# A change to a kernel

A Trainium2 kernel in raw Bass. Each change is traced through the code before it is run; then its result is given, and at the end why.

## The inputs

The reference program's inputs, by name, type and shape:

~~~text
x: float32 [8, 128, 256]
ctx_512: float32 [8, 128, 64]
g_xattn: float32 [2]
g_ffn: float32 [2]
L0_ffn_w_gate_up: float32 [1408, 256]
L0_ffn_w_down: float32 [256, 704]
L1_xattn_Wq: float32 [2048, 256]
L1_xattn_w_kc_q: float32 [16, 128, 192]
L1_xattn_w_kc_kv: float32 [16, 128, 64]
L1_xattn_W_qr: float32 [16, 192, 64]
L1_xattn_W_kr: float32 [16, 64, 64]
L1_xattn_Wo: float32 [256, 2048]
L1_ffn_w_up_q: int32 [1024, 256]
L1_ffn_w_up_scale: float32 [1024, 4]
L1_ffn_b_up: float32 [1024]
L1_ffn_w_up_lora_a: float32 [256, 16]
L1_ffn_w_up_lora_b: float32 [16, 1024]
L1_ffn_w_down_q: int32 [256, 1024]
L1_ffn_w_down_scale: float32 [256, 16]
L1_ffn_b_down: float32 [256]
L1_ffn_w_down_lora_a: float32 [1024, 16]
L1_ffn_w_down_lora_b: float32 [16, 256]
~~~

## The kernel

This version passes the check below. Parts that the changes do not touch are left out, as marked.

~~~python
from contextlib import ExitStack
import concourse.bass as bass
import numpy as np
from concourse import mybir
ACT = mybir.ActivationFunctionType
ALU = mybir.AluOpType
X = mybir.AxisListType.X
F32 = mybir.dt.float32
BF16 = mybir.dt.bfloat16
I32 = mybir.dt.int32
P = 128
NB, S, D = 8, 128, 256
DC = D // P
CTX = 64
# ... lines 15 to 30 left out
H1, DCQ, R = 16, 192, 64
HP = H1 // 2
QT = 4
PT2 = HP // QT
# ... lines 35 to 41 left out
def stacked_ffn_attention_kernel(nc, x, ctx_kv, g_xattn, g_ffn, w1, w2, wq, kcq, kckv, wqr_t, wkr_t, wo_t,
                                 upq_t, ups_t, b_up, up_a_t, up_b, dnq_t, dns_t, b_dn, dn_a_t, dn_b,
                                 ident_in, cosq, sinq, cosk, sink, out):
    with ExitStack() as stack:
        def sb(name, shape, dt=F32):
            return stack.enter_context(nc.sbuf_tensor(name, shape, dt))
# ... lines 48 to 52 left out
        PB = [psum("PB0"), psum("PB1")]
        PAb = [t[:, :].bitcast(BF16) for t in PA]
        PBb = [t[:, :].bitcast(BF16) for t in PB]
        ident = sb("ident", [P, P])
# ... lines 57 to 62 left out
        tx = sb("tx", [P, 2])
        tf = sb("tf", [P, 2])
        ck = sb("ck", [P, CTX])
        sk = sb("sk", [P, CTX])
        W1T = sb("W1T", [P, DC, FO], BF16)
        w1s_b = sb("w1s_b", [P, FO])
        W2T = sb("W2T", [P, IC, D], BF16)
        w2s_b = sb("w2s_b", [P, D])
        WC = sb("WC", [P, DC, HP * CW])
        M = sb("M", [P, 2, HP, 4, 64])
        N2 = sb("N2", [P, HP, D])
        WU = sb("WU", [P, DC, FH])
        WD = sb("WD", [P, HC, D])
        b3 = sb("b3", [P, FH + D], BF16)
        arena = sb("arena", [P, 9216 + 7168 + 8192 + 1920])
        used = [0]
        def take(words):
            used[0] += words
            return arena[:, used[0] - words:used[0]]
        area1 = take(9216)
        QC = [area1[:, i * 768:(i + 1) * 768] for i in (0, 1)]
        QS = [area1[:, i * 768:(i + 1) * 768] for i in (2, 3)]
# ... lines 85 to 91 stand in the diff
        w1q = area1[:, 2816:4224].bitcast(BF16).rearrange("p (c d) -> p c d", c=OC)
        w2_in = area1[:, 4224:5632].rearrange("p (c d) -> p c d", c=2)
        w2q = area1[:, 5632:6336].bitcast(BF16).rearrange("p (c d) -> p c d", c=2)
        diag = area1[:, 6336:8000].rearrange("p (c d) -> p c d", c=OC + 2)
        area0 = take(7168)
        PT = area0[:, 0:4096].rearrange("p (k c) -> p k c", k=KP)
        OT = area0[:, 4096:5120].rearrange("p (k c) -> p k c", k=2)
        early = [area0[:, 4096 + i * D:4096 + (i + 1) * D].rearrange("p (h d) -> p h d", d=HD) for i in range(2)]
# ... lines 100 to 105 left out
        def share():
            late[0] += D
            return fold[0][:, late[0] - D:late[0]]
        at0, x1, xh2, xqm, dn0, x2, xh3, x3, xh4, yo = (share() for _ in range(10))
        cq, sq = fold[0][:, 3072:3072 + CW], fold[0][:, 3072 + CW:3072 + 2 * CW]
        late_parts = [t.rearrange("p (h d) -> p h d", d=HD) for t in (at0, xh2)]
# ... lines 112 to 117 left out
        b_in = small[0:3, 0:FH + D]
        bs = small[0:3, FH + D:].bitcast(BF16)
        b_part = sb("b_part", [3, FH + D], BF16)
        lu_a = small[32:32 + LR, 0:D]
        lu_b = small[32:32 + LR, D:D + FH]
        ld_a = small[64:64 + LR, 0:FH]
        ld_b = small[64:64 + LR, FH:FH + D]
        x0 = sb("x0", [P, D])
        xr = sb("xr", [P, D])
        ctx0 = sb("ctx0", [P, CTX])
# ... lines 128 to 135 left out
        mr2 = sb("mr2", [P, HQ])
        nm0 = sb("nm0", [P, 2, 3, KP * G], BF16)
        mT0 = sb("mT0", [3 * HQ, P], BF16)
        rs0 = sb("rs0", [P, 2, G, 4])
        qx = sb("qx", [P, 4])
        qh = sb("qh", [P, 3])
# ... lines 142 to 150 stand in the diff
        st = [sb(f"st{n}", [P, 7]) for n in range(4)]
        mv = [sb(f"mv{n}", [P, 2]) for n in range(4)]
        rv = [sb(f"rv{n}", [P, 5]) for n in range(4)]
        def many(name, n):
            return [sem(f"{name}{i}") for i in range(n)]
        l_ident, l_const, l_w1, l_w2, l_small = sem("l_ident"), sem("l_const"), sem("l_w1"), sem("l_w2"), sem("l_small")
        l_heads, l_rope, l_out, l_up, l_dn = many("l_heads", 4), sem("l_rope"), many("l_out", 2), sem("l_up"), sem("l_dn")
        l_x0, l_xr, l_sines, l_tables, l_ctx0, l_ctx1, l_mrow0, stored = (sem("l_x0"), sem("l_xr"), sem("l_sines"), sem("l_tables"), sem("l_ctx0"), sem("l_ctx1"), sem("l_mrow0"),
                                                          sem("stored"))
        pool_setup, dve_setup, gates_ready = sem("pool_setup"), sem("dve_setup"), sem("gates_ready")
        w1q_ready, w2q_ready, diag_ready = sem("w1q_ready"), sem("w2q_ready"), sem("diag_ready")
        ffn0_full, ffn0_taken = sem("ffn0_full"), sem("ffn0_taken")
        fold_full, fold_taken, fold_lora = many("fold_full", 2), many("fold_taken", 2), sem("fold_lora")
        lora_added, down_dequantised, bias_link = sem("lora_added"), sem("down_dequantised"), sem("bias_link")
        ln_ve, ln_pow = many("ln_ve", 4), many("ln_pow", 4)
        dve_link = sem("dve_link")
        sq_ready = sem("sq_ready")
        k_part, sk_ready, v_ready = many("k_part", 4), sem("sk_ready"), sem("v_ready")
        qT_full, kT_full, qst_ready, kst_ready = sem("qT_full"), sem("kT_full"), sem("qst_ready"), sem("kst_ready")
        s0_full, max0_done = many("s0_full", KP), many("max0_done", KP)
        nm0_ready, mT0_full, mT0_ready = sem("nm0_ready"), sem("mT0_full"), sem("mT0_ready")
        s0T_full, exp0_done = many("s0T_full", KP), many("exp0_done", KP)
        pv0_full, ot_ready, oT_full = sem("pv0_full"), sem("ot_ready"), sem("oT_full")
        x1_ready = sem("x1_ready")
        xq_ready = sem("xq_ready")
        xqT_full, xqT_ready, gate_full, up_full = sem("xqT_full"), sem("xqT_ready"), sem("gate_full"), sem("up_full")
        gs_ready, us_ready, th_ready = sem("gs_ready"), sem("us_ready"), sem("th_ready")
        hq_ready = sem("hq_ready")
        hqT_full, hqT_ready, dn0_full = many("hqT_full", 2), many("hqT_ready", 2), sem("dn0_full")
        dn0_ready, x2_ready = sem("dn0_ready"), sem("x2_ready")
        kr_part, kr_ready, xh3_ready = many("kr_part", 2), sem("kr_ready"), sem("xh3_ready")
        xT3_full, xT3_ready = sem("xT3_full"), sem("xT3_ready")
# ... lines 183 to 190 stand in the diff
        def schedule(eng, before, step, after):
            before()
            step(0, True, False)
            with eng.Fori(1, NB - 1) as i:
                step(i, True, True)
            step(NB - 1, False, True)
            after()
        def schedule_q(eng, before, step, after):
            before()
            step(0, True, False, True)
            with eng.Fori(1, NB - 2) as i:
                step(i, True, True, True)
            step(NB - 2, True, True, False)
            step(NB - 1, False, True, False)
            after()
        def value(eng, n):
            return n if isinstance(n, int) else eng.snap(n)
        def wait(eng, s, n):
            if not (isinstance(n, int) and n <= 0):
                eng.wait_ge(s, n)
# ... lines 211 to 213 left out
        wqrT, wkrT = fold[0][0:64, 0:HP * CW], fold[0][0:64, HP * CW:HP * CW + H1 * R]
        def out_in(c):
            a = area1[:, 4096 + c * 2560:4096 + (c + 1) * 2560]
# ... lines 217 to 223 left out
        def _(sp):
            def batch(dram, n):
                return (dram[n] if isinstance(n, int) else dram[bass.ds(n, 1)].rearrange("b s d -> (b s) d"))
            def load(dst, dram, n, s, *used):
                for u in used:
                    wait(sp, u, value(sp, n))
                sp.dma_start(dst[:], batch(dram, n)).then_inc(s, 16)
            def maxima0(n):
                wait(sp, mT0_ready, value(sp, n + 1))
                for e in range(2):
                    sp.dma_start(Qst[64 * e + KROWS:64 * e + MROWS, :, :], mT0[48 * e:48 * e + 48, :]).then_inc(l_mrow0, 16)
            def store(n):
                wait(sp, y_ready, value(sp, n + 2))
# ... lines 237 to 244 left out
            def before():
                load(x0, x, 0, l_x0)
                load(ctx0, ctx_kv, 0, l_ctx0)
                sp.dma_start(ident[:], ident_in).then_inc(l_ident, 16)
# ... lines 249 to 264 left out
                sp.dma_start(b_in[:, FH:FH + D], b_dn.partition_broadcast(3)).then_inc(l_small, 16)
# ... lines 266 to 272 left out
                for blk in range(D // BLK):
# ... lines 274 to 292 left out
            def step(i, a, f, q):
                if a:
                    load(xr, x, i + 1, l_xr, x1_ready)
# ... lines 296 to 304 left out
            schedule_q(sp, before, step, lambda: store(NB - 1))
            sp.wait_ge(stored, 16 * (NB + 1))
        @block.gpsimd
        def _(pool):
            nc.gpsimd.memset(ones_b[:], 1.0).then_inc(pool_setup, 1)
            nc.gpsimd.memset(onesf[:], 1.0).then_inc(pool_setup, 1)
            nc.gpsimd.memset(neghalf[:], -0.5).then_inc(pool_setup, 1)
            nc.gpsimd.memset(Sq[:, :, KROWS:64], 0.0).then_inc(pool_setup, 1)
            nc.gpsimd.memset(Sk[:, :, MROWS:64], 0.0).then_inc(pool_setup, 1)
# ... lines 314 to 320 stand in the diff
            slots = Sk[:, :, 0:KROWS].rearrange("p k (a b d) -> p k a b d", a=2, b=3)
            cv = ctx0[:].rearrange("p (k d) -> p k d", d=HD)
            twice = [P, KV, 2, HD]
            one = onesf[:, 0:KV * HD].rearrange("p (k d) -> p k d", d=HD)
            one2 = onesf[:].rearrange("p (k b d) -> p k b d", b=2, d=HD)
            def keys0(n):
                t, v = value(pool, n), value(pool, n + 1)
                wait(pool, l_ctx0, value(pool, 16 * n + 16))
                wait(pool, kT_full, t)
                nc.gpsimd.tensor_tensor(slots[:, :, :, 0, :], cv.unsqueeze(2).broadcast_to(twice), one2, ALU.mult).then_inc(k_part[0], 1)
                nc.gpsimd.tensor_tensor(slots[:, :, 1, 2, :], cv, one, ALU.mult)
# ... lines 332 to 334 left out
                nc.gpsimd.tensor_tensor(slots[:, :, :, 1, :], rk1[:].unsqueeze(2).broadcast_to(twice), one2, ALU.mult).then_inc(k_part[2], 1)
                wait(pool, k_part[2], v)
                nc.gpsimd.tensor_tensor(rk2[:], rk1[:], slots[:, :, 0, 1, :], ALU.subtract).then_inc(k_part[3], 1)
                wait(pool, k_part[3], v)
                nc.gpsimd.tensor_tensor(slots[:, :, 0, 2, :], rk2[:], one, ALU.mult).then_inc(sk_ready, 1)
# ... lines 340 to 345 stand in the diff
                nc.gpsimd.tensor_tensor(kt1[:], ctx1[:], ck[:], ALU.mult).then_inc(kr_part[0], 1)
                nc.gpsimd.tensor_tensor(kt2[:, 0:32], ctx1[:, 32:64], sk[:, 0:32], ALU.mult)
# ... lines 348 to 354 stand in the diff
            def biases():
                n = FH + D
                row, ones3 = b3[0:3, :], onesf[0:3, 0:1].broadcast_to([3, n])
                def one_row(r):
                    return ident[0:3, r:r + 1].broadcast_to([3, n])
                steps = [0]
                def link(ins):
                    steps[0] += 1
                    ins.then_inc(bias_link, 1)
                    pool.wait_ge(bias_link, steps[0])
                pool.wait_ge(l_small, 16 * 6)
                link(nc.gpsimd.tensor_tensor(bs, b_in, ones3, ALU.mult))
                link(nc.gpsimd.tensor_tensor(row, bs, one_row(0), ALU.mult))
                for r in (1, 2):
                    link(nc.gpsimd.tensor_tensor(b_in, b_in, bs, ALU.subtract))
                    link(nc.gpsimd.tensor_tensor(bs, b_in, ones3, ALU.mult))
# ... lines 371 to 377 stand in the diff
                nc.gpsimd.memset(b3[:], 0.0).then_inc(pool_setup, 1)
# ... lines 379 to 385 stand in the diff
                values0(1)
                power(1, 1)
            def step(i, a, f, q):
                u, v, w, x = value(pool, i), value(pool, i + 1), value(pool, i + 2), value(pool, i + 3)
                keys1(i)
                if f:
                    power(3, u)
                power(2, v)
                if q:
# ... lines 395 to 402 stand in the diff
            def gates():
                act.wait_ge(l_const, 16 * 4)
                nc.scalar.activation(tx[:], gx[:], ACT.Tanh).then_inc(gates_ready, 1)
                nc.scalar.activation(tf[:], gf[:], ACT.Tanh).then_inc(gates_ready, 1)
                act.wait_ge(gates_ready, 2)
# ... lines 408 to 412 left out
            def scales0():
                act.wait_ge(w1q_ready, 1)
                act.wait_ge(w2q_ready, 1)
                for k in range(OC + 2):
                    sc = w1c[:, 1, k:k + 1] if k < OC else w2c[:, 1, k - OC:k - OC + 1]
                    nc.scalar.activation(diag[:, k, :], ident[:], ACT.Copy, scale=sc).then_inc(diag_ready, 1)
            def weights0():
# ... lines 420 to 423 left out
                nc.scalar.copy(W2T[:, 0:IC - 1, :], PAb[0][:, 0:(IC - 1) * D].rearrange("p (c d) -> p c d", d=D))
                nc.scalar.copy(W2T[0:ILAST, IC - 1, :], PAb[0][0:ILAST, (IC - 1) * D:IC * D]).then_inc(ffn0_taken, 1)
                act.wait_ge(ffn0_full, 4)
                nc.scalar.copy(w1s_b[:, 0:1024], PA[1][:]).then_inc(ffn0_taken, 1)
                act.wait_ge(ffn0_full, 5)
                nc.scalar.copy(w1s_b[:, 1024:FO], PA[0][:, 0:FO - 1024]).then_inc(ffn0_taken, 1)
# ... lines 430 to 436 stand in the diff
                nc.scalar.copy(dst[:, :, 0, :], src[:, :, 0, :])
                nc.scalar.copy(dst[:, :, 3, :], src[:, :, 3, :])
                nc.scalar.copy(dst[0:64, :, 1, :], src[0:64, :, 1, :])
                nc.scalar.copy(dst[64:128, :, 2, :], src[64:128, :, 2, :]).then_inc(fold_taken[0], 1)
            def fold_out(c):
                act.wait_ge(fold_full[c], 6)
                nc.scalar.copy(N2[:, 4 * c:4 * c + 4, :], PB[c][:].rearrange("p (a d) -> p a d", a=4)).then_inc(fold_taken[c], 1)
# ... lines 444 to 458 left out
            def tokens0(v):
                wait(act, xqT_full, v)
                nc.scalar.activation(xqT, PA[1][:, 0:DC * P].rearrange("p (c s) -> p c s", s=P), ACT.Copy, bias=-MAGIC).then_inc(xqT_ready, 1)
# ... lines 462 to 464 left out
            def hidden0(v):
                wait(act, hqT_full[0], v)
                nc.scalar.activation(hqT[:, 0:4, :], PB[0][:, 0:512].rearrange("p (c s) -> p c s", s=P),
                                     ACT.Copy, bias=-MAGIC).then_inc(hqT_ready[0], 1)
                wait(act, hqT_full[1], v)
                nc.scalar.activation(hqT[:, 4, :], PB[0][:, 512:512 + P], ACT.Copy, bias=-MAGIC)
                nc.scalar.activation(hqT[0:ILAST, 5, :], PB[0][0:ILAST, 512 + P:512 + 2 * P],
                                     ACT.Copy, bias=-MAGIC).then_inc(hqT_ready[1], 1)
# ... lines 473 to 476 left out
                wait(act, qp_full[j], v)
                nc.scalar.copy(qp[:, j * PT2:(j + 1) * PT2, :],
                               PB[(j + 1) % 2][:, 768:1024].rearrange("p (a s) -> p a s", s=P)).then_inc(qp_ready[j], 1)
            def exp1(v, e):
                wait(act, nm1_ready[e], v)
# ... lines 482 to 488 stand in the diff
                nc.scalar.copy(P1T[:, e, :], PB[1 - e][:]).then_inc(pT_ready[e], 1)
# ... lines 490 to 496 stand in the diff
            def relu1(v, half):
                wait(act, up1_full[half], v)
                nc.scalar.activation(h2T[:, 4 * half:4 * half + 4, :],
                                     PB[1][:, 512 * half:512 * half + 512].rearrange("p (c s) -> p c s", s=P),
                                     ACT.Relu).then_inc(h2T_ready[half], 1)
# ... lines 502 to 518 left out
            def step(i, a, f):
                u, v, w = value(act, i), value(act, i + 1), value(act, i + 2)
                tokens0(v)
                if f:
                    contexts1(u, 0)
                tanh0(v)
                if f:
                    contexts1(u, 1)
# ... lines 527 to 554 left out
                probs1(v, 0)
                probs1(v, 1)
            def after():
                contexts1(NB, 0)
                contexts1(NB, 1)
                ffn_tokens1(NB)
                relu1(NB, 0)
                relu1(NB, 1)
            schedule(act, before, step, after)
        @block.vector
        def _(dve):
# ... lines 566 to 570 left out
            def row_scales(w_in, c):
                step_of_setup(nc.vector.tensor_reduce(c[:, 0, :], w_in, X, ALU.max, apply_absolute_value=True))
                step_of_setup(nc.vector.tensor_scalar(c[:, 1, :], c[:, 0, :], 1.0 / QMAX, QEPS, ALU.mult, ALU.max))
                step_of_setup(nc.vector.reciprocal(c[:, 2, :], c[:, 1, :]))
            def quantise(w_in, wq_out, c, n, ready):
                for k in range(n):
                    ins = nc.vector.tensor_scalar(w_in[:, k, :], w_in[:, k, :], c[:, 2, k:k + 1], MAGIC, ALU.mult, ALU.add)
# ... lines 578 to 584 stand in the diff
                nc.vector.tensor_copy(dst[:, :, 0, :], src[:, :, 0, :])
                nc.vector.tensor_copy(dst[:, :, 3, :], src[:, :, 3, :])
                nc.vector.tensor_copy(dst[0:64, :, 1, :], src[0:64, :, 1, :])
                nc.vector.tensor_copy(dst[64:128, :, 2, :], src[64:128, :, 2, :]).then_inc(fold_taken[1], 1)
            def dequantise_up():
                dve.wait_ge(l_up, 16 * 5)
                step_of_setup(nc.vector.scalar_tensor_tensor(WU[:].rearrange("p c h -> p (c h)"), upq, -7.5, ups, ALU.add, ALU.mult))
            def fold_up():
                for c in range(DC):
                    dve.wait_ge(fold_lora, 1 + c)
                    nc.vector.tensor_tensor(WU[:, c, :], WU[:, c, :], PB[c][:], ALU.add).then_inc(lora_added, 1)
            def dequantise_down():
                dve.wait_ge(l_dn, 16 * 3)
                step_of_setup(nc.vector.scalar_tensor_tensor(WD[:].rearrange("p c d -> p (c d)"), dnq, -7.5, dns, ALU.add, ALU.mult))
                nc.vector.memset(yo[:, 2:3], 0.0).then_inc(down_dequantised, 1)
            def fold_down(c):
                dve.wait_ge(fold_lora, 3 + c)
                half = WD[:, 4 * c:4 * c + 4, :].rearrange("p c d -> p (c d)")
                nc.vector.tensor_tensor(half, half, PB[1][:], ALU.add).then_inc(lora_added, 1)
# ... lines 604 to 607 left out
            def link(ins):
                linked[1] += 1
                ins.then_inc(dve_link, 1)
                wait(dve, dve_link, linked[0] + linked[1])
            def statistics(n, src):
                link(nc.vector.bn_stats(st[n][:, 0:6], src))
                nc.vector.memset(st[n][:, 6:7], 0.0)
                link(nc.vector.bn_aggr(mv[n][:], st[n][:, 0:6]))
                nc.vector.tensor_scalar(rv[n][:, 0:1], mv[n][:, 1:2], LN_EPS, None, ALU.add).then_inc(ln_ve[n], 1)
                link(nc.vector.tensor_scalar(rv[n][:, 2:3], mv[n][:, 1:2], LN_EPS, -0.5, ALU.add, ALU.mult))
            def apply(n, v, parts):
                half, y0, a, y1 = rv[n][:, 2:3], rv[n][:, 1:2], rv[n][:, 3:4], rv[n][:, 4:5]
                wait(dve, ln_pow[n], v)
                link(nc.vector.scalar_tensor_tensor(a, y0, half, y0, ALU.mult, ALU.mult))
                link(nc.vector.scalar_tensor_tensor(y1, a, 1.5, y0, ALU.add, ALU.mult))
                for dst, part in parts:
                    ins = nc.vector.tensor_scalar(dst, part, mv[n][:, 0:1], y1, ALU.subtract, ALU.mult)
                return ins
            def normalise(n, v, src, parts):
                statistics(n, src)
                return apply(n, v, parts)
            def minus_parts(m_in, nm, r1, r2, ready):
                link(nc.vector.tensor_scalar(nm(0), m_in, -1.0, None, ALU.mult))
                link(nc.vector.scalar_tensor_tensor(r1, m_in, -1.0, nm(0), ALU.mult, ALU.subtract))
                link(nc.vector.tensor_copy(nm(1), r1))
                link(nc.vector.tensor_tensor(r2, r1, nm(1), ALU.subtract))
                nc.vector.tensor_copy(nm(2), r2).then_inc(ready, 1)
            def scale_of(src, c):
                link(nc.vector.tensor_reduce(c[:, 0:1], src, X, ALU.max, apply_absolute_value=True))
                link(nc.vector.tensor_scalar(c[:, 1:2], c[:, 0:1], 1.0 / QMAX, QEPS, ALU.mult, ALU.max))
                link(nc.vector.reciprocal(c[:, 2:3], c[:, 1:2]))
            linked = [0, 0]
            def queries0(v):
                wait(dve, l_x0, value(dve, 16 * v))
                to, of = xh1[:].rearrange("p (k g e) d -> p e k g d", k=KP, g=G), x0[:].rearrange("p (k e g d) -> p e k g d", k=KP, e=2, g=G)
                link(normalise(0, v, x0[:], [(to[:, e], of[:, e]) for e in range(2)]))
            def query_parts0(v, scratch):
                rq1, rq2 = scratch
                qv = Sq[:, :, 0:KROWS].rearrange("p h (a d) -> p h a d", d=HD)
                wait(dve, qT_full, value(dve, v - 1))
                link(nc.vector.tensor_copy(qv[:, :, 0:3, :], xh1[:].unsqueeze(2).broadcast_to([P, HQ, 3, HD])))
                link(nc.vector.tensor_tensor(rq1, xh1[:], qv[:, :, 0, :], ALU.subtract))
                link(nc.vector.tensor_copy(qv[:, :, 3:5, :], rq1.unsqueeze(2).broadcast_to([P, HQ, 2, HD])))
                link(nc.vector.tensor_tensor(rq2, rq1, qv[:, :, 3, :], ALU.subtract))
# ... lines 652 to 661 left out
            def residual0(v):
                o = PA[0][:].rearrange("p (a g j c) -> p a g j c", a=2, g=G, j=4)
                wait(dve, oT_full, v)
                link(nc.vector.reciprocal(rs0[:], o[:, :, :, :, HD]))
                for a in range(2):
                    ins = nc.vector.tensor_tensor(at0.rearrange("p (a j g d) -> p a j g d", a=2, j=4, g=G)[:, a],
                                                  o[:, a].rearrange("p g j c -> p j g c")[:, :, :, 0:HD],
                                                  rs0[:, a].rearrange("p g j -> p j g").unsqueeze(3).broadcast_to([P, 4, G, HD]),
                                                  ALU.mult)
# ... lines 671 to 679 stand in the diff
            def hidden0(v):
                wait(dve, gate_full, v)
                nc.vector.scalar_tensor_tensor(gs, PA[0][:, 0:FI], qx[:, 1:2], w1s_b[:, 0:FI], ALU.mult, ALU.mult).then_inc(gs_ready, 1)
                wait(dve, up_full, v)
                nc.vector.scalar_tensor_tensor(us, PA[1][:, 0:FI], qx[:, 3:4], w1s_b[:, FI:FO], ALU.mult, ALU.mult).then_inc(us_ready, 1)
                wait(dve, gs_ready, v)
                wait(dve, us_ready, v)
                link(nc.vector.tensor_tensor(gu, gs, us, ALU.mult))
                wait(dve, th_ready, v)
                link(nc.vector.scalar_tensor_tensor(hm, th, 1.0, gu, ALU.add, ALU.mult))
                scale_of(hm, qh)
                nc.vector.tensor_scalar(hqm, hm, qh[:, 2:3], MAGIC, ALU.mult, ALU.add).then_inc(hq_ready, 1)
            def residual1(v, f):
                if f:
                    wait(dve, x3_ready, value(dve, v - 1))
                wait(dve, dn0_full, v)
                nc.vector.scalar_tensor_tensor(dn0, PB[0][:, 0:D], qh[:, 1:2], w2s_b[:], ALU.mult, ALU.mult).then_inc(dn0_ready, 1)
                wait(dve, dn0_ready, v)
                nc.vector.tensor_tensor(x2, x1, dn0, ALU.add).then_inc(x2_ready, 1)
            def tokens1(v):
                wait(dve, x2_ready, v)
                normalise(2, v, x2, [(xh3, x2)]).then_inc(xh3_ready, 1)
            def rope1(v, j, f):
# ... lines 703 to 708 left out
                for dst, table in ((QC[j % 2], cq), (QS[j % 2], sq)):
                    ins = nc.vector.tensor_tensor(pairs(dst), tile, table[:].unsqueeze(1).broadcast_to([P, PT2, CW]), ALU.mult)
                ins.then_inc(qs_ready[j], 1)
            def maxima1(v):
                for e in range(2):
                    r = slice(e * HP, (e + 1) * HP)
                    wait(dve, s1_full[e], v)
                    nc.vector.tensor_reduce(mx1[:, r], PB[1 - e][:].rearrange("p (h s) -> p h s", s=P),
# ... lines 717 to 733 stand in the diff
            def ffn_tokens1(v):
                apply(3, v, [(xh4, x3)]).then_inc(xh4_ready, 1)
            def result(v):
                wait(dve, y_full, v)
                wait(dve, stored, value(dve, 16 * v))
                nc.vector.scalar_tensor_tensor(yo, PA[1][:, 512:512 + D], tf[:, 1:2], x3, ALU.mult, ALU.add).then_inc(y_ready, 1)
            def before():
# ... lines 741 to 743 left out
                step_of_setup(nc.vector.tensor_copy(ident_b[:], ident[:]))
# ... lines 745 to 752 left out
                quantise(w2_in, w2q, w2c, 2, w2q_ready)
                queries0(2)
                query_parts0(2, early)
                dequantise_up()
                fold_rope()
                fold_up()
# ... lines 759 to 776 stand in the diff
                if f:
                    residual2(u)
                    ffn_statistics1(u)
                    ffn_tokens1(u)
                residual1(v, f)
                tokens1(v)
# ... lines 783 to 792 left out
                    maximum0(w, 3)
                    maxima0(w)
                rope1(v, 2, f)
                if q:
                    queries0(x)
                rope1(v, 3, f)
# ... lines 799 to 806 stand in the diff
                if full:
                    assert linked[1] == LINKS
                    linked[0], linked[1] = first + (NB - 3) * LINKS, 0
# ... lines 810 to 817 stand in the diff
                result(NB)
            schedule_q(dve, before, step, after)
        @block.tensor
        def _(pe):
            def mm(out_, lhsT, rhs, start=True, stop=True):
                return nc.tensor.matmul(out_, lhsT, rhs, start=start, stop=stop, skip_group_check=True)
            def fold_heads(hg):
                pe.wait_ge(l_heads[hg], 32)
                a, b = heads_in(hg)
                for c in range(DC):
                    if hg:
                        pe.wait_ge(fold_taken[c], hg)
                    for h in range(4):
                        ins = mm(PB[c][:, h * 256:h * 256 + DCQ], a[:, h, c * P:(c + 1) * P], b[:, h, :])
# ... lines 832 to 839 left out
            def weights0_down():
                pe.wait_ge(w2q_ready, 1)
                pe.wait_ge(ffn0_taken, 1)
                for c in range(IC):
                    w = P if c < IC - 1 else ILAST
                    for oc in range(2):
                        ins = nc.tensor.transpose(PAb[0][0:w, c * D + oc * P:c * D + (oc + 1) * P],
# ... lines 847 to 849 left out
                for n, (k0, k1) in enumerate(((0, 8), (8, OC), (OC, OC + 2))):
                    pe.wait_ge(ffn0_taken, 2 + n)
                    for k in range(k0, k1):
                        ins = mm(PA[(n + 1) % 2][:, (k - k0) * P:(k - k0 + 1) * P], onesf[:], diag[:, k, :])
                    ins.then_inc(ffn0_full, 1)
            def fold_rope():
                pe.wait_ge(l_rope, 32)
                for c in range(2):
                    pe.wait_ge(fold_taken[c], 4)
                    for a in range(4):
# ... lines 860 to 863 left out
                        mm(o[:, 0:64], wqrT[:, q0:q0 + P], k0)
                        mm(o[0:64, 64:128], wqrT[:, q0 + P:q0 + 192], k0)
                        mm(o[64:128, 128:192], wqrT[:, q0 + 192:q0 + 256], k1)
                        ins = mm(o[:, 192:256], wqrT[:, q0 + 256:q0 + CW], k1)
                    ins.then_inc(fold_full[c], 1)
            def fold_out(c):
# ... lines 870 to 872 left out
                for h in range(8):
                    e = 64 * (h % 2)
                    ins = mm(PB[c][e:e + 64, (h // 2) * D:(h // 2 + 1) * D], b[:, h, :], a[:, h, :])
                ins.then_inc(fold_full[c], 1)
            def fold_up():
                pe.wait_ge(l_small, 16 * 6)
                for c in range(DC):
                    pe.wait_ge(fold_taken[c], 5)
                    for h in range(2):
                        ins = mm(PB[c][:, h * 512:(h + 1) * 512], lu_a[:, c * P:(c + 1) * P], lu_b[:, h * 512:(h + 1) * 512])
                    ins.then_inc(fold_lora, 1)
            def fold_down(c):
# ... lines 885 to 888 left out
                for h in range(4):
                    k = c * 4 + h
                    ins = mm(PB[1][:, h * D:(h + 1) * D], ld_a[:, k * P:(k + 1) * P], ld_b[:])
                ins.then_inc(fold_lora, 1)
            def stacks0(v):
                t = value(pe, v - 1)
# ... lines 895 to 906 left out
            def scores0(v, kp):
# ... lines 908 to 912 left out
                for g in range(G):
                    for e in range(2):
                        r = slice(64 * e, 64 * e + KROWS)
                        ins = mm(PA[kp % 2][:, e * 512 + g * P:e * 512 + (g + 1) * P], Qst[r, kp * G + g, :], Kst[r, kp, :])
# ... lines 917 to 920 left out
            def scores0T(v, kp):
                if kp == 0:
                    wait(pe, mT0_ready, v)
                    wait(pe, l_mrow0, value(pe, 32 * v))
                if kp >= 2:
                    wait(pe, exp0_done[kp - 2], v)
                for e in range(2):
                    r = slice(64 * e, 64 * e + MROWS)
                    ins = mm(PA[(kp + 1) % 2][:, e * 512:(e + 1) * 512], Kst[r, kp, :], Qst[r, kp * G:(kp + 1) * G, :])
                ins.then_inc(s0T_full[kp], 1)
            def values0(v):
# ... lines 932 to 934 left out
                for k in range(KV):
                    j = 32 * (k % 4)
                    ins = mm(PA[1][j:j + 32, (k // 4) * 512:(k // 4 + 1) * 512], Vaug[:, k, :], PT[:, k // 2, (k % 2) * 512:(k % 2 + 1) * 512])
                ins.then_inc(pv0_full, 1)
            def outputs0(v):
                wait(pe, ot_ready, v)
                for b in range(8):
                    ins = nc.tensor.transpose(PA[0][:, b * P:(b + 1) * P], OT[:, b // 4, (b % 4) * P:(b % 4 + 1) * P], ident[:])
                ins.then_inc(oT_full, 1)
            def tokens0(v):
                wait(pe, xq_ready, v)
                for c in range(DC):
                    ins = nc.tensor.transpose(PA[1][:, c * P:(c + 1) * P], xqm[:, c * P:(c + 1) * P], ident[:])
                ins.then_inc(xqT_full, 1)
            def gate_up0(v):
                wait(pe, xqT_ready, v)
                wait(pe, y_ready, value(pe, v - 1))
                for half, full in ((0, gate_full), (1, up_full)):
                    for a, b in ((0, 512), (512, FI)):
                        for c in range(DC):
                            ins = mm(PA[half][:, a:b], xqT[:, c, :], W1T[:, c, half * FI + a:half * FI + b], c == 0, c == DC - 1)
                    ins.then_inc(full, 1)
            def hidden0(v, f):
# ... lines 958 to 963 stand in the diff
                    if c == 3:
                        ins.then_inc(hqT_full[0], 1)
                ins.then_inc(hqT_full[1], 1)
            def down0(v):
                for c in range(IC):
# ... lines 969 to 971 left out
                    ins = mm(PB[0][:, 0:D], hqT[0:w, c, :], W2T[0:w, c, :], c == 0, c == IC - 1)
                ins.then_inc(dn0_full, 1)
            def tokens1(v):
                wait(pe, xh3_ready, v)
                wait(pe, kr_ready, v)
                for c in range(DC):
                    nc.tensor.transpose(PB[0][:, c * P:(c + 1) * P], xh3[:, c * P:(c + 1) * P], ident[:])
                nc.tensor.transpose(PB[0][:, DC * P:(DC + 1) * P], KR[:, 0:P], ident[:]).then_inc(xT3_full, 1)
            def latent1(v, j, f):
# ... lines 981 to 984 left out
                if j == 0:
                    wait(pe, xT3_ready, v)
                    if f:
                        wait(pe, h2T_ready[0], value(pe, v - 1))
                tile = PB[(j + 1) % 2]
                for k in range(PT2 * 3):
                    if j == 0 and f and k == 4:
                        wait(pe, h2T_ready[1], value(pe, v - 1))
# ... lines 993 to 995 left out
                    for c in range(DC):
                        ins = mm(tile[:, k * P:(k + 1) * P], WC[:, c, w0:w0 + P], xT3[:, c, :], c == 0, c == DC - 1)
                ins.then_inc(ql_full[j], 1)
            def project1(v, j):
                tile = PB[(j + 1) % 2]
                wait(pe, qs_ready[j], v)
                for a in range(PT2):
                    p = j * PT2 + a
                    o = tile[:, 768 + a * P:768 + (a + 1) * P]
                    for cs, q in enumerate((QC[j % 2], QS[j % 2])):
                        q0 = a * CW
                        mm(o[0:64, :], M[:, cs, p, 0, :], q[:, q0:q0 + P], cs == 0, False)
                        mm(o[64:128, :], M[:, cs, p, 3, :], q[:, q0 + 2 * P:q0 + 3 * P], cs == 0, False)
                    for cs, q in enumerate((QC[j % 2], QS[j % 2])):
                        ins = mm(o, M[:, cs, p, 1:3, :].rearrange("p k c -> p (k c)"), q[:, a * CW + P:a * CW + 2 * P], False, cs == 1)
                ins.then_inc(qp_full[j], 1)
            def scores1(v, e):
                r = slice(64 * e, 64 * e + 64)
                wait(pe, qp_ready[2 + e], v)
                for p in range(HP):
                    if e == 0 and p == 6:
                        wait(pe, qp_ready[3], v)
# ... lines 1018 to 1044 stand in the diff
                for c in range(DC):
                    ins = nc.tensor.transpose(PB[0][:, 512 + c * P:512 + (c + 1) * P], xh4[:, c * P:(c + 1) * P], ident[:])
                ins.then_inc(xT4_full, 1)
            def up1(v, half):
                if half == 0:
                    wait(pe, xT4_ready, v)
                for k in range(4 * half, 4 * half + 4):
                    o = PB[1][:, k * P:(k + 1) * P]
                    for c in range(DC):
                        mm(o, WU[:, c, k * P:(k + 1) * P], xT4[:, c, :], c == 0, False)
                    ins = mm(o, b3[:, k * P:(k + 1) * P], ones_b[:], False, True)
                ins.then_inc(up1_full[half], 1)
            def down1(v, half):
                y = PA[1][:, 512:512 + D]
                wait(pe, h2T_ready[half], v)
                for k in range(4 * half, 4 * half + 4):
                    mm(y, h2T[:, k, :], WD[:, k, :], k == 0, False)
# ... lines 1062 to 1068 stand in the diff
                stacks0(1)
                fold_heads(1)
                for kp in range(KP):
                    scores0(1, kp)
                fold_heads(2)
                maxima0(1)
# ... lines 1075 to 1078 left out
                weights0_up()
                weights0_down()
                fold_up()
                pe.wait_ge(ffn0_taken, 6)
                values0(1)
                outputs0(1)
# ... lines 1085 to 1105 stand in the diff
                    scores0(w, 0)
                down0(v)
                if a:
                    scores0(w, 1)
                if f:
# ... lines 1111 to 1143 left out
                if a:
                    outputs0(w)
                if f:
                    down1(u, 0)
                probs1(v, 0)
                if f:
# ... lines 1150 to 1157 stand in the diff
                up1(NB, 0)
                up1(NB, 1)
                down1(NB, 0)
                down1(NB, 1)
            schedule(pe, before, step, after)
def rope_table(length, dim):
# ... lines 1164 to 1166 left out
def rope_constants():
    sin, cos = rope_table(S, DCQ)
    half = DCQ // 2
    partner = np.concatenate([sin[:, half:], -sin[:, :half]], axis=1)
# ... lines 1171 to 1173 left out
    sin_k, cos_k = rope_table(S, CTX)
    sin_k = np.concatenate([-sin_k[:, :CTX // 2], sin_k[:, CTX // 2:]], axis=1)
    return rows(cos), rows(partner), cos_k, np.ascontiguousarray(sin_k)
def kernel(x, ctx_512, g_xattn, g_ffn, L0_ffn_w_gate_up, L0_ffn_w_down, L1_xattn_Wq, L1_xattn_w_kc_q, L1_xattn_w_kc_kv,
# ... lines 1178 to 1184 left out
    arrays = {
# ... lines 1186 to 1188 left out
        "wqr_t": a(L1_xattn_W_qr).reshape(H1 * DCQ, R).T,
        "wkr_t": a(L1_xattn_W_kr).reshape(H1 * CTX, R).T,
        "wo_t": a(L1_xattn_Wo).reshape(D, H1, P).transpose(2, 1, 0),
# ... lines 1192 to 1195 left out
        "ident": np.eye(P, dtype=np.float32), "cosq": cosq, "sinq": sinq, "cosk": cosk, "sink": sink,
# ... lines 1197 to 1200 left out
    out = nc.dram_tensor("out_0", (NB, S, D), F32, kind="ExternalOutput").ap()
# ... lines 1202 to 1204 left out
~~~

## The check

Each version is built for the chip and then run in the instruction-level simulator with its race detector on. The run must end, and the outputs must be finite and agree with the reference within bounds. A version can fail by a data race, a semaphore race, a deadlock, NaN or inf, wrong values, a read of memory that it has not written, or a refusal by the build. The simulator fills memory that was never written with NaN and refuses most reads of bytes that still belong to an earlier tile. The race detector takes semaphore waits and drains, with what follows from them, as order. Queue order serves between TensorE's matmuls and transposes, except in the row-tile case below; on another engine it does not order a compute instruction's write after an earlier compute instruction's read, whatever the distance. It also counts as data races, when nothing orders them, two engines on one PSUM bank and 32-partition quadrant, reads included; two matmuls from different row tiles of one tiling mode into one bank and quadrant; and two Pool instructions in which different Q7 cores both read or both write the same 16 partitions, the cores being counted from each operand's start partition. A wait on an engine's compute instruction covers its earlier compute instructions. Most reads of SBUF or PSUM bytes last written under another tensor's name are refused, padding included.

## Change 1, to the kernel above

~~~diff
--- before.py
+++ after.py
@@ -85,7 +85,6 @@
         qp = area1[:, 3072:4096].rearrange("p (a s) -> p a s", a=HP)
         P1 = area1[:, 0:2048].rearrange("p (a s) -> p a s", a=2)
         P1T = area1[:, 4096:6144].rearrange("p (a s) -> p a s", a=2)
-        cx = area1[:, 6144:7168].rearrange("p (h c) -> p h c", h=H1)
         cxT = area1[:, 7168:8192].rearrange("p (a s) -> p a s", a=HP)
         h2T = area1[:, 8192:9216].rearrange("p (a s) -> p a s", a=HC)
         w1_in = area1[:, 0:2816].rearrange("p (c d) -> p c d", c=OC)
@@ -142,9 +141,10 @@
         ctx1 = sb("ctx1", [P, CTX])
         kt1 = sb("kt1", [P, CTX])
         kt2 = sb("kt2", [P, CTX])
-        KR = sb("KR", [P, 2 * CTX + 1])
+        KR = sb("KR", [P, 2 * CTX])
         mx1 = sb("mx1", [P, H1])
         nm1 = sb("nm1", [P, H1])
+        sum1 = sb("sum1", [P, H1])
         rs1 = sb("rs1", [P, H1])
         w1c = sb("w1c", [P, 3, OC])
         w2c = sb("w2c", [P, 3, 2])
@@ -183,8 +183,9 @@
         ql_full, qs_ready, qp_full, qp_ready = many("ql_full", QT), many("qs_ready", QT), many("qp_full", QT), many("qp_ready", QT)
         s1_full, max1_done = many("s1_full", 2), many("max1_done", 2)
         nm1_ready, exp1_done = many("nm1_ready", 2), many("exp1_done", 2)
-        pT_full, pT_ready, pv1_full = many("pT_full", 2), many("pT_ready", 2), many("pv1_full", 2)
-        cx_ready, cxT_full, cxT_ready = many("cx_ready", 2), many("cxT_full", 2), many("cxT_ready", 2)
+        rs1_ready, p1_ready = many("rs1_ready", 2), many("p1_ready", 2)
+        pT_full, pT_ready = many("pT_full", 2), many("pT_ready", 2)
+        cxT_full, cxT_ready = many("cxT_full", 2), many("cxT_ready", 2)
         o1_full, x3_ready = sem("o1_full"), sem("x3_ready")
         xh4_ready, xT4_full, xT4_ready = sem("xh4_ready"), sem("xT4_full"), sem("xT4_ready")
         up1_full, h2T_ready, y_full, y_ready = many("up1_full", 2), many("h2T_ready", 2), sem("y_full"), sem("y_ready")
@@ -314,7 +315,6 @@
             nc.gpsimd.memset(Sk[:, :, KROWS:MROWS], 1.0).then_inc(pool_setup, 1)
             nc.gpsimd.memset(Vaug[:, :, HD:HD + 1], 1.0).then_inc(pool_setup, 1)
             nc.gpsimd.memset(Vaug[:, :, HD + 1:32], 0.0).then_inc(pool_setup, 1)
-            nc.gpsimd.memset(KR[:, 2 * CTX:2 * CTX + 1], 1.0).then_inc(pool_setup, 1)
             def power(n, v):
                 wait(pool, ln_ve[n], v)
                 nc.gpsimd.tensor_tensor(rv[n][:, 1:2], rv[n][:, 0:1], neghalf[:], ALU.pow).then_inc(ln_pow[n], 1)
@@ -340,6 +340,11 @@
             def values0(n):
                 wait(pool, pv0_full, value(pool, n))
                 nc.gpsimd.tensor_tensor(Vaug[:, :, 0:HD], cv, one, ALU.mult).then_inc(v_ready, 1)
+            def probs1(v, e):
+                wait(pool, rs1_ready[e], v)
+                p = P1[:, e, :].rearrange("p (h s) -> p h s", s=P)
+                nc.gpsimd.tensor_tensor(p, p, rs1[:, e * HP:(e + 1) * HP].unsqueeze(2).broadcast_to([P, HP, P]),
+                                        ALU.mult).then_inc(p1_ready[e], 1)
             def keys1(n):
                 v = value(pool, n + 1)
                 wait(pool, l_ctx1, value(pool, 16 * n + 16))
@@ -348,7 +353,7 @@
                 nc.gpsimd.tensor_tensor(kt2[:, 32:64], ctx1[:, 0:32], sk[:, 32:64], ALU.mult).then_inc(kr_part[1], 1)
                 wait(pool, kr_part[0], v)
                 wait(pool, kr_part[1], v)
-                wait(pool, pv1_full[1], value(pool, n))
+                wait(pool, cxT_full[1], value(pool, n))
                 nc.gpsimd.tensor_tensor(KR[:, 0:2 * CTX].rearrange("p (a c) -> p a c", a=2),
                                         kt1[:].unsqueeze(1).broadcast_to([P, 2, CTX]),
                                         kt2[:].unsqueeze(1).broadcast_to([P, 2, CTX]), ALU.add).then_inc(kr_ready, 1)
@@ -371,7 +376,7 @@
                     link(nc.gpsimd.tensor_tensor(b_part[:], bs, one_row(r), ALU.mult))
                     link(nc.gpsimd.tensor_tensor(row, row, b_part[:], ALU.add))
             def before():
-                pool.wait_ge(pool_setup, 9)
+                pool.wait_ge(pool_setup, 8)
                 power(0, 1)
                 keys0(0)
                 values0(0)
@@ -379,7 +384,7 @@
                 nc.gpsimd.memset(M[:], 0.0).then_inc(pool_setup, 1)
                 pool.wait_ge(l_ident, 16)
                 pool.wait_ge(l_const, 16 * 4)
-                pool.wait_ge(pool_setup, 11)
+                pool.wait_ge(pool_setup, 10)
                 power(0, 2)
                 keys0(1)
                 biases()
@@ -395,8 +400,10 @@
                     power(0, x)
                     keys0(i + 2)
                     values0(i + 2)
+                probs1(v, 0)
                 if a:
                     power(1, w)
+                probs1(v, 1)
             schedule_q(pool, before, step, lambda: power(3, NB))
         @block.scalar
         def _(act):
@@ -430,7 +437,7 @@
                 act.wait_ge(ffn0_full, 6)
                 nc.scalar.activation(w2s_b[:], PA[1][:, 0:D], ACT.Copy, scale=tf[:, 0:1]).then_inc(ffn0_taken, 1)
             def fold_rope():
-                act.wait_ge(pool_setup, 11)
+                act.wait_ge(pool_setup, 10)
                 act.wait_ge(fold_full[0], 5)
                 src = PB[0][:].rearrange("p (a k c) -> p a k c", a=4, k=4)
                 dst = M[:, 0, 0:4, :, :]
@@ -482,7 +489,7 @@
                 for p in range(HP):
                     k = e * HP + p
                     ins = nc.scalar.activation(P1[:, e, p * P:(p + 1) * P], PB[1 - e][:, p * P:(p + 1) * P], ACT.Exp,
-                                               bias=nm1[:, k:k + 1])
+                                               bias=nm1[:, k:k + 1], accum_out=sum1[:, k:k + 1])
                 ins.then_inc(exp1_done[e], 1)
             def probs1(v, e):
                 wait(act, pT_full[e], v)
@@ -490,7 +497,7 @@
             def contexts1(v, half):
                 wait(act, cxT_full[half], v)
                 nc.scalar.copy(cxT[:, 4 * half:4 * half + 4, :],
-                               PB[0][:, 512 * half:512 * half + 512].rearrange("p (a s) -> p a s", s=P)).then_inc(cxT_ready[half], 1)
+                               PB[1][:, 512 * half:512 * half + 512].rearrange("p (a s) -> p a s", s=P)).then_inc(cxT_ready[half], 1)
             def ffn_tokens1(v):
                 wait(act, xT4_full, v)
                 nc.scalar.copy(xT4, PB[0][:, 512:512 + DC * P].rearrange("p (c s) -> p c s", s=P)).then_inc(xT4_ready, 1)
@@ -578,7 +585,7 @@
                 step_of_setup(ins)
                 nc.vector.tensor_scalar(wq_out, w_in, MAGIC, None, ALU.subtract).then_inc(ready, 1)
             def fold_rope():
-                dve.wait_ge(pool_setup, 11)
+                dve.wait_ge(pool_setup, 10)
                 dve.wait_ge(fold_full[1], 5)
                 src = PB[1][:].rearrange("p (a k c) -> p a k c", a=4, k=4)
                 dst = M[:, 0, 4:8, :, :]
@@ -671,9 +678,9 @@
                 link(ins)
                 wait(dve, l_xr, value(dve, 16 * v))
                 nc.vector.scalar_tensor_tensor(x1, at0, tx[:, 0:1], xr[:], ALU.mult, ALU.add).then_inc(x1_ready, 1)
+                wait(dve, x1_ready, v)
             def tokens0(v):
-                wait(dve, x1_ready, v)
-                link(normalise(1, v, x1, [(xh2, x1)]))
+                link(apply(1, v, [(xh2, x1)]))
                 scale_of(xh2, qx)
                 nc.vector.tensor_scalar(qx[:, 3:4], qx[:, 1:2], 0.5, None, ALU.mult)
                 nc.vector.tensor_scalar(xqm, xh2, qx[:, 2:3], MAGIC, ALU.mult, ALU.add).then_inc(xq_ready, 1)
@@ -717,17 +724,13 @@
                                             X, ALU.max).then_inc(max1_done[e], 1)
                     wait(dve, max1_done[e], v)
                     nc.vector.tensor_scalar(nm1[:, r], mx1[:, r], -1.0, None, ALU.mult).then_inc(nm1_ready[e], 1)
-            def contexts1(v, e):
-                o = PB[1 - e][:].rearrange("p (h c) -> p h c", c=P)
-                wait(dve, pv1_full[e], v)
-                link(nc.vector.reciprocal(rs1[:, e * HP:(e + 1) * HP], o[:, :, CTX]))
-                nc.vector.tensor_tensor(cx.rearrange("p (a e) c -> p a e c", e=2)[:, :, e, :], o[:, :, 0:CTX],
-                                        rs1[:, e * HP:(e + 1) * HP].unsqueeze(2).broadcast_to([P, HP, CTX]),
-                                        ALU.mult).then_inc(cx_ready[e], 1)
+            def sums1(v, e):
+                wait(dve, exp1_done[e], v)
+                nc.vector.reciprocal(rs1[:, e * HP:(e + 1) * HP], sum1[:, e * HP:(e + 1) * HP]).then_inc(rs1_ready[e], 1)
             def residual2(v):
                 wait(dve, y_ready, v)
                 wait(dve, o1_full, v)
-                nc.vector.scalar_tensor_tensor(x3, PB[1][:, 0:D], tx[:, 1:2], x2, ALU.mult, ALU.add).then_inc(x3_ready, 1)
+                nc.vector.scalar_tensor_tensor(x3, PB[0][:, 0:D], tx[:, 1:2], x2, ALU.mult, ALU.add).then_inc(x3_ready, 1)
             def ffn_statistics1(v):
                 wait(dve, x3_ready, v)
                 statistics(3, x3)
@@ -759,18 +762,16 @@
                 dequantise_down()
                 clear()
                 residual0(1)
+                statistics(1, x1)
                 tokens0(1)
                 linked[0], linked[1] = linked[1], 0
-            LINKS = 42
+            LINKS = 40
             def step(i, a, f, q):
                 full = a and f and q
                 if full:
                     first = linked[0]
                     linked[0] = value(dve, first + (i - 1) * LINKS)
                 u, v, w, x = value(dve, i), value(dve, i + 1), value(dve, i + 2), value(dve, i + 3)
-                if f:
-                    contexts1(u, 0)
-                    contexts1(u, 1)
                 hidden0(v)
                 if not f:
                     fold_down(0)
@@ -799,8 +800,12 @@
                 if q:
                     query_parts0(x, late_parts)
                 maxima1(v)
+                sums1(v, 0)
                 if a:
                     residual0(w)
+                    statistics(1, x1)
+                sums1(v, 1)
+                if a:
                     tokens0(w)
                 if f:
                     result(u)
@@ -810,8 +815,6 @@
                 else:
                     linked[0], linked[1] = linked[0] + linked[1], 0
             def after():
-                contexts1(NB, 0)
-                contexts1(NB, 1)
                 residual2(NB)
                 ffn_statistics1(NB)
                 ffn_tokens1(NB)
@@ -958,6 +961,8 @@
                 wait(pe, hq_ready, v)
                 if not f:
                     pe.wait_ge(fold_taken[0], 6)
+                else:
+                    wait(pe, x3_ready, value(pe, v - 1))
                 for c in range(IC):
                     w = P if c < IC - 1 else ILAST
                     ins = nc.tensor.transpose(PB[0][0:w, c * P:(c + 1) * P], hqm[:, c * P:c * P + w], ident[:])
@@ -1018,27 +1023,23 @@
                     ins = mm(PB[1 - e][:, p * P:(p + 1) * P], qp[r, p, :], xT3[r, DC, :])
                 ins.then_inc(s1_full[e], 1)
             def probs1(v, e):
-                wait(pe, exp1_done[e], v)
+                wait(pe, p1_ready[e], v)
                 for p in range(HP):
                     ins = nc.tensor.transpose(PB[1 - e][:, p * P:(p + 1) * P], P1[:, e, p * P:(p + 1) * P], ident[:])
                 ins.then_inc(pT_full[e], 1)
-            def values1(v, e):
-                wait(pe, pT_ready[e], v)
-                for p in range(HP):
-                    ins = mm(PB[1 - e][:, p * P:p * P + CTX + 1], P1T[:, e, p * P:(p + 1) * P], KR[:, CTX:2 * CTX + 1])
-                ins.then_inc(pv1_full[e], 1)
             def contexts1(v):
-                wait(pe, cx_ready[0], v)
-                wait(pe, cx_ready[1], v)
-                for p in range(HP):
-                    ins = nc.tensor.transpose(PB[0][:, p * P:(p + 1) * P], cx[:, 2 * p:2 * p + 2, :].rearrange("p h c -> p (h c)"), ident[:])
-                    if p % 4 == 3:
-                        ins.then_inc(cxT_full[p // 4], 1)
+                wait(pe, pT_ready[0], v)
+                wait(pe, pT_ready[1], v)
+                for half in range(2):
+                    for e in range(2):
+                        ins = mm(PB[1][64 * e:64 * e + 64, half * 512:(half + 1) * 512], KR[:, CTX:2 * CTX],
+                                 P1T[:, e, half * 512:(half + 1) * 512])
+                    ins.then_inc(cxT_full[half], 1)
             def outputs1(v):
                 for p in range(HP):
                     if p % 4 == 0:
                         wait(pe, cxT_ready[p // 4], v)
-                    ins = mm(PB[1][:, 0:D], cxT[:, p, :], N2[:, p, :], p == 0, p == HP - 1)
+                    ins = mm(PB[0][:, 0:D], cxT[:, p, :], N2[:, p, :], p == 0, p == HP - 1)
                 ins.then_inc(o1_full, 1)
             def ffn_tokens1(v):
                 wait(pe, xh4_ready, v)
@@ -1062,7 +1063,7 @@
                 if half == 1:
                     mm(y, ones_b[:], b3[:, FH:FH + D], False, True).then_inc(y_full, 1)
             def before():
-                pe.wait_ge(pool_setup, 9)
+                pe.wait_ge(pool_setup, 8)
                 fold_heads(0)
                 pe.wait_ge(l_ident, 16)
                 pe.wait_ge(dve_setup, 1)
@@ -1085,21 +1086,17 @@
                 fold_out(0)
             def step(i, a, f):
                 u, v, w = value(pe, i), value(pe, i + 1), value(pe, i + 2)
-                if f:
-                    values1(u, 0)
                 tokens0(v)
                 if f:
-                    values1(u, 1)
+                    contexts1(u)
                 gate_up0(v)
                 if f:
-                    contexts1(u)
+                    outputs1(u)
                 else:
                     fold_out(1)
                 if a:
                     stacks0(w)
-                if f:
-                    outputs1(u)
-                else:
+                if not f:
                     fold_down(0)
                 hidden0(v, f)
                 if a:
@@ -1150,8 +1147,6 @@
                     down1(u, 1)
                 probs1(v, 1)
             def after():
-                values1(NB, 0)
-                values1(NB, 1)
                 contexts1(NB)
                 outputs1(NB)
                 ffn_tokens1(NB)
~~~

### Trace

1. Hunks in order.
- `cx` (area1 6144:7168) goes.
- `KR` shrinks from 129 to 128 columns; `sum1` [P, 16] is added.
- `pv1_full`, `cx_ready` go; `rs1_ready`, `p1_ready` (two each) arrive.
- The `KR` ones memset goes; `pool_setup` waits become 8 and 10.
- Pool gains `probs1`, which scales `P1` in place; `keys1` waits on `cxT_full[1]`.
- ACT `exp1` gains `accum_out`; ACT `contexts1` reads `PB[1]` instead of `PB[0]`.
- DVE: `tokens0` splits into `statistics(1, x1)` and `apply`; `contexts1` becomes `sums1`; `residual2` reads `PB[0]`; `LINKS` is 40.
- PE: `hidden0` waits on `x3_ready`; `values1` goes; `contexts1` multiplies into `PB[1]`; `outputs1` writes `PB[0]` and moves before `stacks0`.

2. `pool_setup`. The memsets left are `ones_b`, `onesf`, `neghalf`, `Sq`, two of `Sk` and two of `Vaug`, which makes 8. `b3` and `M` make 10. The waits for 8 and 10 agree with the count. A leftover higher wait in an omitted line cannot be judged.

3. Does the new algebra give the same heads? Old `cx` viewed as `(a e)` put head 2a+e at columns 64e of pair a, and the transpose put it at partitions 64e of pair p. Now `PB[1][64*e:64*e+64, half*512:...]` gets `KR[:, 64:128].T @ P1T[:, e, half*512:...]`, where column p*128+s is pair p. ACT copies `4*half:4*half+4` to `cxT`. The layout matches. `P1` is multiplied by 1/sum per (query, head) before the transpose, while s is still on partitions, so `rs1[:, e*HP:(e+1)*HP].unsqueeze(2)` scales the right rows. `exp1` uses k = e*8+p for `sum1`, and `sums1` takes the same slice.

4. Legality of those matmuls: K = 128, M = 64, N = 512 fp32, one bank each. The column tiles are 0 and 64 and the row tile is the whole array. The Trainium skill says a `first_mm` clears bits only over the quadrants written, so e=1 with start=True leaves e=0's data alone. Only different row tiles would collide, and there is one row tile.

5. Is `KR` still batch u when `contexts1(u)` reads it? Pool `keys1(i)` waits `cxT_full[1]` ≥ i. At i=0 there is no wait; at i=1 one `contexts1(1)` must have finished; at i=7, seven. The increment is on the last matmul, half 1, e=1, so all `KR` reads are covered. The removed ones column has no reader left.

6. `PB[1]` before `contexts1(u)`: transposes e=0 went to `PB[1]`, and ACT copied them out, raising `pT_ready[0]`. e=1 went to `PB[0]` with `pT_ready[1]`. Both are waited for first. That also clears `PB[0]` for `outputs1(u)`. ACT's half 0 copy reads bank 0 of `PB[1]` while PE may be filling bank 1. These banks differ. The next `PB[1]` writers (`latent1` j=0, `up1`) follow `outputs1`, which waits `cxT_ready[0]` and `cxT_ready[1]`, so ACT's reads are done.

7. `PB[0]` bank 0 now carries the output projection. The next PE write there is `hidden0(v)`, transposing into columns 0:768. Is DVE `residual2` finished? For f the added `wait(pe, x3_ready, value(pe, v - 1))` is met by `residual2(u)`, the reader itself. In `after`, `ffn_tokens1(NB)` writes columns 512:768, the other bank, and itself waits on `xh4_ready`.

8. Could that wait hang? DVE runs `hidden0(v)`, then `residual2(u)`, which needs `o1_full`, raised by PE `outputs1(u)` before PE `hidden0`. `outputs1` needs `cxT_ready[1]`, raised by ACT after `tanh0(v)`; `tanh0` depends on the gate side, and `gate_up0(v)` precedes `outputs1(u)`. `residual2` also needs `y_ready` ≥ u, from the previous trip. Nothing points backward.

9. Softmax chain: ACT `exp1` raises `exp1_done[e]` on its last activation; DVE `sums1` waits, writes `rs1`, raises `rs1_ready[e]`; Pool waits and multiplies; PE waits `p1_ready[e]`; its transposes overwrite `PB[1-e]`, which ACT has finished reading through this chain. `sum1` is first written by the accumulator of each activation, before any read. The Trainium skill allows ACTIVATE an accumulator output with a [P,1] bias.

10. Reuse on the next trip. ACT overwrites `sum1` after `nm1_ready(v+1)`, raised by a DVE instruction later than `sums1(v)`; a wait covers earlier ones. DVE overwrites `rs1` after `exp1_done(v+1)`, issued by ACT after it waited `pT_full(v)`, which follows PE and hence Pool `p1_ready(v)`. `P1` shares area1 0:2048 with `QC` and part of `QS`; the opening waits of `rope1` are left out, but its input tile comes from `latent1(v+1)`, queued on PE behind the transposes and therefore behind Pool. `P1T` is rewritten after `pT_full(v+1)`, later on PE than `contexts1(v)`. `cxT` likewise follows `cxT_full`, after the previous `outputs1`.

11. Pool operands of `probs1` are SBUF, and all start at partition 0, so each core stays on its own 16 partitions. The in-place read and write name the same elements.

12. Pool order against DVE at trip 0: `keys0(2)`, `values0(2)`, `probs1(1,0)`, `power(1,2)`, `probs1(1,1)`. DVE: `maxima1(1)`, `sums1(1,0)`, `residual0(2)`, `statistics(1)`, `sums1(1,1)`, `apply`. `power(1,2)` needs `ln_ve[1]`, issued before `sums1(1,1)`; `apply` follows. `residual0(2)` needs `outputs0(2)`, which PE issues before `probs1(1,0)`. At the last trip, a is false on both engines and both `probs1` calls remain.

13. Is there a new cycle through SP? PE `probs1(v,0)` now sits behind Pool `keys0(i+2)`, which needs the `ctx0` load of batch i+2, and `down1(u,1)`, hence `result(u)`, sits behind that. If SP stored batch i-1 before that load, a cycle would form. The order in SP's `step` is left out. DVE already needs the matching `x0` load (`queries0(x)`) before `result(u)`, so that load at least precedes the store; no printed line shows the `ctx0` load behind it.

14. `LINKS`: two `contexts1` calls carried one link each, so 42-2 = 40. `sums1` has none; `statistics` plus `apply` keep the 3 and 2 of `normalise`. `before` adds `statistics(1, x1)` with the same total, and Pool's `power(1, 1)` serves its `apply`.

15. The tensors' own sizes grow by 64 minus 4 bytes per partition; the total cannot be formed.

16. Weighing: no printed line leaves an access unordered. The riskiest new access is PE `hidden0` writing `PB[0]` over the projection that `residual2` reads, closed by the added `x3_ready` wait. Residual doubt lies in the unseen SP order. The forecast is a pass.

Verdict before the run: it passes the check (chance of passing: 87 in 100).

### Result

The version passed the check.

## Why change 1 passed

A near version failed with a data race:

~~~text
PsumBankConflict: PSUM bank conflict (core 0): PE WRITE(PB0) and the earlier DVE READ(PB0) both use PSUM bank 4, partitions 0-31, and nothing orders them: the earlier instruction is DVE instruction #170 and engine PE is only synchronized with DVE instructions through #169.
[cut]
~~~

From that version to this one:

~~~diff
--- before.py
+++ after.py
@@ -962,4 +962,6 @@
                 if not f:
                     pe.wait_ge(fold_taken[0], 6)
+                else:
+                    wait(pe, x3_ready, value(pe, v - 1))
                 for c in range(IC):
                     w = P if c < IC - 1 else ILAST
~~~

The easiest place to break is the move of the output projection from `PB[1]` to `PB[0]`. `residual2(u)` on DVE now reads `PB[0][:, 0:D]`, and PE `hidden0(v)` then transposes into `PB[0]` columns from 0.

Without the new line, PE waits only on `hq_ready`. DVE raises it with its last instruction of `hidden0(v)`, just before `residual2(u)`. The near version's message fits this: PE is synchronised through DVE #169 and the unordered read of `PB0` is #170. Likely #169 is the `hqm` write and #170 the `x3` instruction; the message names no source line.

The added `wait(pe, x3_ready, value(pe, v - 1))` is met by the increment on the `x3` instruction itself, so the read has finished. In the first trip no projection has been made, so `f` is false and the wait is not needed.

Before the change the projection stood in `PB[1]`. Its next PE writer, `up1(u, 0)` (queued before `latent1(v, 0)`, which waits for `h2T_ready`), waits for `xT4_ready`, which follows `xh4_ready`, raised on DVE after `residual2`.

The deciding rule is in the message and in the PSUM skill page: two engines on one bank and 32-partition quadrant must be ordered. The page says such a collision on trn2 raises an error and can corrupt data; neither version was run on a chip (not run).

The trace in hindsight. The forecast was right. Step 7 decided it: it named the `hidden0` write over the bank that `residual2` reads and closed it with the `x3_ready` wait, the very line that the near version lacks.

Step 8 has one false detail: `residual2` needs `y_ready` "from the previous trip". At i=1 the previous trip ran no `result`, since `f` is false there; the count of 1 must come from an increment not printed. `store(n)` waiting for `n + 2` agrees with that.

Step 13 rested on the left-out SP order, step 2 on omitted waits, step 10 on the left-out opening of `rope1`, and step 15 left the space total open. The pass settles these doubts for this check.

To carry over. When a result is moved to another PSUM tensor, find the next matmul or transpose into that bank and check that its wait covers the reader's own instruction, not merely an earlier one on the same engine.
